# A change to a kernel

A Trainium2 kernel in Tile for eight cores. Each change is traced through the code before it is run; then its result is given, and at the end why.

## The inputs

From the reference program:

~~~python
kernel_name = 'mk_prb_d1_jaxref_r4_a31bfd'
_drawn_inputs = setup_float32
def setup_float32(seed: int=0):
    np.random.seed(seed)
    _w = jnp.asarray
    def _L0_attn_setup():
        import jax, jax.numpy as jnp
        import numpy as np
        import math
        B, L, D_MODEL = (2, 512, 256)
        NUM_HEADS = 16
        FEATURE_DIM = 16
        HEAD_DIM = D_MODEL // NUM_HEADS
        EPS = 1e-12
        def taylor_exp(x):
            d = x.shape[-1]
            r2 = math.sqrt(2.0)
            rd = math.sqrt(d)
            rrd = math.sqrt(rd)
            x2 = (x[..., :, None] * x[..., None, :]).reshape(*x.shape[:-1], d * d) / r2
            ones = jnp.ones_like(x[..., :1])
            return jnp.concatenate([ones, x / rrd, x2 / rd], axis=-1)
        key = jax.random.key(0)
        k0, k1, k2, k3, k4 = jax.random.split(key, 5)
        hidden_states = jax.random.normal(k0, (B, L, D_MODEL), dtype=jnp.float32)
        s = 1.0 / math.sqrt(D_MODEL)
        Wq = jax.random.normal(k1, (FEATURE_DIM * NUM_HEADS, D_MODEL), dtype=jnp.float32) * s
        Wk = jax.random.normal(k2, (FEATURE_DIM * NUM_HEADS, D_MODEL), dtype=jnp.float32) * s
        Wv = jax.random.normal(k3, (NUM_HEADS * HEAD_DIM, D_MODEL), dtype=jnp.float32) * s
        Wo = jax.random.normal(k4, (D_MODEL, NUM_HEADS * HEAD_DIM), dtype=jnp.float32) * s
        return {'hidden_states': hidden_states, 'Wq': Wq, 'Wk': Wk, 'Wv': Wv, 'Wo': Wo}
    _L0_attn_in = _L0_attn_setup()
    def _L0_ffn_setup():
        import jax, jax.numpy as jnp
        import numpy as np
        E = 8
        TOP_K = 2
        DIM = 256
        HID = 512
        key = jax.random.key(0)
        k1, k2, k3, k4, k5 = jax.random.split(key, 5)
        s = 0.02
        x = jax.random.normal(k1, (2, 512, DIM), dtype=jnp.float32)
        Wg = jax.random.normal(k2, (DIM, E), dtype=jnp.float32) * s
        W1 = jax.random.normal(k3, (E, DIM, HID), dtype=jnp.float32) * s
        W2 = jax.random.normal(k4, (E, DIM, HID), dtype=jnp.float32) * s
        W3 = jax.random.normal(k5, (E, HID, DIM), dtype=jnp.float32) * s
        return {'x': x, 'Wg': Wg, 'W1': W1, 'W2': W2, 'W3': W3}
    _L0_ffn_in = _L0_ffn_setup()
    _d = {'L0_attn_hidden_states': _L0_attn_in['hidden_states'], 'L0_attn_Wq': _L0_attn_in['Wq'], 'L0_attn_Wk': _L0_attn_in['Wk'], 'L0_attn_Wv': _L0_attn_in['Wv'], 'L0_attn_Wo': _L0_attn_in['Wo'], 'L0_ffn_Wg': _L0_ffn_in['Wg'], 'L0_ffn_W1': _L0_ffn_in['W1'], 'L0_ffn_W2': _L0_ffn_in['W2'], 'L0_ffn_W3': _L0_ffn_in['W3']}
    _x0 = _d['L0_attn_hidden_states']
    _d['L0_attn_hidden_states'] = jax.random.normal(jax.random.fold_in(jax.random.key(0), 1), (8, 512, 256), dtype=_x0.dtype)
    del _x0
    return _d
def setup_float32(seed=0):
    import zlib
    import numpy as np
    out = dict(_drawn_inputs(seed))
    spreads = {}
    factors = {'L0_ffn_Wg': 3.884, 'L0_ffn_W1': 3.387, 'L0_ffn_W2': 3.356, 'L0_ffn_W3': 3.354}
    for name, (base, spread) in spreads.items():
        noise = np.random.default_rng([zlib.crc32(name.encode()), seed]).standard_normal(out[name].shape)
        drawn = base * np.exp(spread * noise) if base else spread * noise
        out[name] = jnp.asarray(drawn.astype(out[name].dtype))
    for name, factor in factors.items():
        out[name] = (out[name] * factor).astype(out[name].dtype)
    return out
def setup_inputs():
    return {k: jnp.asarray(v).astype(jnp.bfloat16) for k, v in setup_float32(0).items()}
~~~

## The kernel

This version passes the check below. Lines that stand in the diff are not repeated here, as marked.

~~~python
import concourse.bass as bass
import concourse.tile as tile
from concourse import mybir
from concourse.libnrt import PhysicalAddress, get_dma_mask_from_physical, logical_to_physical_core_id
F32 = mybir.dt.float32
BF16 = mybir.dt.bfloat16
U32 = mybir.dt.uint32
AF = mybir.ActivationFunctionType
OP = mybir.AluOpType
# ... lines 10 to 15 stand in the diff
def kernel(tc: tile.TileContext, ins: dict, outs: list) -> None:
    nc = tc.nc
    x_d = ins["L0_attn_hidden_states"]
    out_d = outs[0]
    from contextlib import ExitStack
    with ExitStack() as st:
        cst = st.enter_context(tc.sbuf_pool(name="cst", bufs=1))
        wk = st.enter_context(tc.sbuf_pool(name="wk", bufs=3))
        psp = st.enter_context(tc.psum_pool(name="psp", bufs=7))
        accp = st.enter_context(tc.psum_pool(name="accp", bufs=1))
        drp = st.enter_context(tc.tile_pool(name="drp", bufs=1, space=bass.MemoryType.DRAM))
        def bank(shape, dt, name):
            return psp.tile(shape, dt, name=name, tag="ps")
        x_sb = cst.tile([128, NT, D], BF16, name="x_sb")
        xv = x_d[0].rearrange("(j p) c -> p j c", p=128)
        nc.sync.dma_start(out=x_sb[:, 0:2], in_=xv[:, 0:2])
        nc.sync.dma_start(out=x_sb[:, 2:4], in_=xv[:, 2:4])
        wraw = {}
        def load_w(eng, n):
            wraw[n] = cst.tile([128, 2, D], BF16, name=f"raw_{n}")
            eng.dma_start(out=wraw[n][:], in_=ins[f"L0_attn_{n}"][:, :].rearrange("(k p) c -> p k c", p=128))
        load_w(nc.sync, "Wq")
        load_w(nc.sync, "Wk")
        wg_sb = cst.tile([128, 2, E], BF16, name="wg_sb")
        nc.sync.dma_start(out=wg_sb[:], in_=ins["L0_ffn_Wg"][:, :].rearrange("(k p) e -> p k e", p=128))
        load_w(nc.sync, "Wv")
        w1 = cst.tile([128, E, 2, HID], BF16, name="W1")
        w2 = cst.tile([128, E, 2, HID], BF16, name="W2")
        w3 = cst.tile([128, E, 4, D], BF16, name="W3")
        def load_expert(e):
            for t, n in ((w1, "W1"), (w2, "W2"), (w3, "W3")):
                nc.sync.dma_start(out=t[:, e], in_=ins[f"L0_ffn_{n}"][e].rearrange("(k p) f -> p k f", p=128))
        for e in range(E):
            load_expert(e)
            if e == 0:
                load_w(nc.sync, "Wo")
        tiny = cst.tile([128, 1], F32, name="tiny")
        nc.vector.memset(tiny[:], 0.0)
        nc.scalar.activation(out=tiny[:], in_=tiny[:], func=AF.Silu)
        warm = cst.tile([128, 512], BF16, name="warm")
        nc.vector.memset(warm[:], 0.0)
        def keep_warm(n, rhs):
            wps = bank([128, 512], F32, "wps")
            for _ in range(n):
                nc.tensor.matmul(wps[:, :rhs.shape[-1]], lhsT=warm[:, :128], rhs=rhs, start=True, stop=True)
        ident = cst.tile([128, 128], BF16, name="ident")
        nc.gpsimd.memset(ident[:], 0.0)
        nc.gpsimd.affine_select(out=ident[:], in_=ident[:], compare_op=OP.not_equal, fill=1.0, base=0,
                                pattern=[[-1, 128]], channel_multiplier=1)
        nhalf = cst.tile([128, NT], F32, name="nhalf")
        nc.vector.memset(nhalf[:], -0.5)
        ones = cst.tile([128, 128], BF16, name="ones")
        nc.vector.memset(ones[:], 1.0)
        par_i = cst.tile([128, 2], mybir.dt.int32, name="par_i")
        nc.gpsimd.iota(par_i[:], pattern=[[16, 2]], base=0, channel_multiplier=1)
        par_j = cst.tile([128, 2], mybir.dt.int32, name="par_j")
        nc.vector.tensor_scalar(out=par_j[:], in0=par_i[:], scalar1=4, scalar2=1,
                                op0=OP.logical_shift_right, op1=OP.bitwise_and)
        par = cst.tile([128, 2], F32, name="par")
        nc.vector.tensor_scalar(out=par[:], in0=par_j[:], scalar1=-0.25, scalar2=0.25, op0=OP.mult, op1=OP.add)
        tri = cst.tile([128, 128], BF16, name="tri")
        nc.gpsimd.affine_select(out=tri[:], in_=ones[:], compare_op=OP.is_ge, fill=0.0, base=0,
                                pattern=[[1, 128]], channel_multiplier=-1)
        iota8 = cst.tile([128, NT, E], F32, name="iota8")
        nc.gpsimd.iota(iota8[:], pattern=[[0, NT], [1, E]], base=0, channel_multiplier=0,
                       allow_small_or_imprecise_dtypes=True)
        iotac = cst.tile([128, C], BF16, name="iotac")
        v17 = cst.tile([128, NT, H, DH + 1], BF16, name="v17")
        nc.vector.memset(v17[:], 1.0)
        st6 = cst.tile([128, NT, 6], F32, name="st6")
        mv = cst.tile([128, NT, 2], F32, name="mv")
        rstd = cst.tile([128, NT], F32, name="rstd")
        veps = cst.tile([128, NT], F32, name="veps")
        xn = cst.tile([128, NT, D], BF16, name="xn")
        def layernorm(hf):
            js = slice(2 * hf, 2 * hf + 2)
            a, b = 2 * hf, 2 * hf + 1
            nc.vector.bn_stats(out=st6[:, a], in_=x_sb[:, a])
            nc.vector.bn_stats(out=st6[:, b], in_=x_sb[:, b])
            nc.vector.bn_aggr(out=mv[:, a], in_=st6[:, a])
            nc.vector.bn_aggr(out=mv[:, b], in_=st6[:, b])
            nc.vector.tensor_scalar(out=veps[:, js], in0=mv[:, js, 1], scalar1=1e-5, scalar2=None, op0=OP.add)
            nc.gpsimd.tensor_tensor(out=rstd[:, js], in0=veps[:, js], in1=nhalf[:, js], op=OP.pow)
        def normalize(hf):
            for j in range(2 * hf, 2 * hf + 2):
                nc.vector.tensor_scalar(out=xn[:, j], in0=x_sb[:, j], scalar1=mv[:, j, 0:1],
                                        scalar2=rstd[:, j:j + 1], op0=OP.subtract, op1=OP.mult)
        wT = {}
        def weight_T(n, evac):
            wT[n] = cst.tile([128, 2, D], BF16, name=f"T_{n}")
            ps = bank([128, 2, 2, 128], BF16, "wtp")
# ... lines 107 to 113 stand in the diff
            for k in range(2):
                for j in range(2):
                    nc.tensor.transpose(ps[:, k, j], xn[:, 2 * hf + j, k * 128:(k + 1) * 128], ident[:])
            evac(out=xnT[:, hf].rearrange("p k t -> p (k t)"), in_=ps[:].rearrange("p k j c -> p (k j c)"))
        q2 = cst.tile([128, 2, 2, 2, 256], BF16, name="q2")
        kT = cst.tile([128, 2, 2, 256], BF16, name="kT")
        def proj(hf):
            pss = {}
            for n in ("Wq", "Wk"):
                ps = pss[n] = bank([128, 2, 256], F32, "pj")
                for m in range(2):
# ... lines 125 to 142 stand in the diff
            for i in range(2 * hf + 2):
                n0 = max(256 * hf, 128 * i)
                W = 256 * hf + 256 - n0
                att[hf, i] = (cst.tile([128, H, W], BF16, name=f"att{hf}{i}"), n0)
                lst += [(hf, i, m) for m in ((0, 1) if W == 256 else (None,))]
            return lst
        def s_unit(hf, i, m):
            a, n0 = att[hf, i]
            W = a.shape[2]
            q0 = n0 - 256 * hf
            ms = (0, 1) if m is None else (m,)
            pss = [bank([128, 512], F32, f"s{u}") for u in range(4)]
            for z, mm in enumerate(ms):
                for u in range(4):
                    r = 32 * u
                    nc.tensor.matmul(pss[u][:, z * 2 * W:(z + 1) * 2 * W],
                                     lhsT=kT[r:r + 32, i // 2, mm, (i % 2) * 128:(i % 2) * 128 + 128],
                                     rhs=q2[r:r + 32, hf, mm, :, q0:q0 + W], start=True, stop=True)
            av = a[:].rearrange("p (m u b) w -> p m u (b w)", m=2, u=4)
            for u in range(4):
                if m is None:
                    nc.scalar.activation(out=av[:, :, u], in_=pss[u][:].rearrange("p (m f) -> p m f", m=2),
                                         func=AF.Square, bias=1.0, scale=1.0)
                else:
                    nc.scalar.activation(out=av[:, m, u], in_=pss[u][:], func=AF.Square, bias=1.0, scale=1.0)
            if n0 == 128 * i:
                for h0 in range(0, 16, 4) if m is None else range(m * 8, m * 8 + 8, 4):
                    nc.gpsimd.affine_select(out=a[:, h0:h0 + 4, 0:128], in_=a[:, h0:h0 + 4, 0:128],
                                            compare_op=OP.is_ge, fill=0.0, base=0, pattern=[[0, 4], [1, 128]],
                                            channel_multiplier=-1)
        sA, sB = s_units(0), s_units(1)
        xT = cst.tile([128, 2, T], BF16, name="xT")
        cs = cst.tile([128, E], F32, name="cs")
        mcs = cst.tile([128, NT, E], F32, name="mcs")
        cen = cst.tile([128, NT, E], F32, name="cen")
        mx = cst.tile([128, NT, 8], F32, name="mx")
        mi = cst.tile([128, NT, 8], U32, name="mi")
        mif = cst.tile([128, NT, 2], F32, name="mif")
        oh = [cst.tile([128, NT, E], F32, name=f"oh{q}") for q in range(2)]
        mask = cst.tile([128, NT, E], BF16, name="mask")
        posm = cst.tile([128, NT, E], BF16, name="posm")
        dlt = cst.tile([128, NT], F32, name="dlt")
        th = cst.tile([128, NT], F32, name="th")
        wt = cst.tile([128, NT, 2], F32, name="wt")
        cb1 = cst.tile([128, NT, E], F32, name="cb1")
        cb2 = cst.tile([128, NT, E], F32, name="cb2")
        comb = cst.tile([128, NT, E], BF16, name="comb")
        slotp = cst.tile([128, 1], F32, name="slotp")
        nc.gpsimd.iota(slotp[:], pattern=[[0, 1]], base=1, channel_multiplier=1,
                       allow_small_or_imprecise_dtypes=True)
        nc.gpsimd.iota(iotac[:], pattern=[[1, C]], base=1, channel_multiplier=0,
                       allow_small_or_imprecise_dtypes=True)
        P = [cst.tile([128, E, C], BF16, name=f"P{j}") for j in range(NT)]
        def build_P(eng, j, b):
# ... lines 197 to 231 stand in the diff
                ps = bank([128, 4 * C], F32, "gp")
                for jj in range(2):
# ... lines 234 to 240 stand in the diff
        with tc.manual_schedule(engines={ET.PE, ET.DVE, ET.Activation}):
            keep_warm(4, warm[:])
            xtp = bank([128, 2, T], BF16, "xTp")
            for k in range(2):
                for j in range(NT):
                    nc.tensor.transpose(xtp[:, k, j * 128:(j + 1) * 128], x_sb[:, j, k * 128:(k + 1) * 128], ident[:])
            layernorm(0)
            layernorm(1)
            nc.scalar.copy(out=xT[:, 0], in_=xtp[:, 0])
            nc.vector.tensor_copy(out=xT[:, 1], in_=xtp[:, 1])
            weight_T("Wq", nc.scalar.copy)
            csp = bank([128, E], F32, "csp")
            for k in range(2):
                nc.tensor.matmul(csp[:], lhsT=ones[:], rhs=wg_sb[:, k], start=(k == 0), stop=(k == 1))
            weight_T("Wk", nc.scalar.copy)
            lgp = bank([128, NT * E], F32, "lgp")
            for j in range(NT):
# ... lines 258 to 269 stand in the diff
            for j in range(NT):
                nc.vector.max(out=mx[:, j], in_=cen[:, j])
            for j in range(NT):
                nc.vector.max_index(out=mi[:, j], in_max=mx[:, j], in_values=cen[:, j])
            xn_T(1, nc.scalar.copy)
            nc.vector.tensor_tensor(out=dlt[:], in0=mx[:, :, 0], in1=mx[:, :, 1], op=OP.subtract)
            nc.vector.tensor_copy(out=mif[:], in_=mi[:, :, 0:2])
# ... lines 277 to 300 stand in the diff
            nc.gpsimd.tensor_scalar(out=wt[:, :, 1], in0=th[:], scalar1=-0.5, scalar2=0.5, op0=OP.mult, op1=OP.add)
            nc.gpsimd.tensor_tensor(out=cb1[:], in0=oh[0][:], in1=wt[:, :, 0:1].to_broadcast([128, NT, E]), op=OP.mult)
            nc.gpsimd.tensor_tensor(out=cb2[:], in0=oh[1][:], in1=wt[:, :, 1:2].to_broadcast([128, NT, E]), op=OP.mult)
            nc.gpsimd.tensor_tensor(out=comb[:], in0=cb1[:], in1=cb2[:], op=OP.add)
            most = nc.values_load(cni[0:1, 0:1])
            with tc.If(most > C):
                ocomb = cst.tile([128, E, NT], F32, name="ocomb")
                ov = cst.tile([128, E, NT], F32, name="ov")
                nc.vector.tensor_scalar(out=ov[:], in0=posm[:].rearrange("p j e -> p e j"), scalar1=float(C), scalar2=None,
                                        op0=OP.is_gt)
# ... lines 311 to 329 stand in the diff
                        nc.vector.scalar_tensor_tensor(out=oacc[:, j], in0=oy[:],
# ... lines 331 to 349 stand in the diff
        def ffn_hg(hf, e):
            hp = bank([128, 4 * C], F32, "hp")
            gp = bank([128, 4 * C], F32, "gp2")
            for p, w in ((hp, w1), (gp, w2)):
                for f in range(4):
                    for k in range(2):
                        nc.tensor.matmul(p[:, f * C:(f + 1) * C], lhsT=w[:, e, k, f * 128:(f + 1) * 128],
                                         rhs=xg[hf][:, k, e], start=(k == 0), stop=(k == 1))
            sl = wk.tile([128, 4 * C], BF16, name="sl")
            nc.scalar.activation(out=sl[:], in_=hp[:], func=AF.Silu)
            act = wk.tile([128, 4, C], BF16, name="act")
            nc.vector.tensor_tensor(out=act[:].rearrange("p f c -> p (f c)"), in0=gp[:], in1=sl[:], op=OP.mult)
            act_t[hf, e] = act
        def ffn_y(hf, e):
            yps = bank([C, D], F32, "yps")
# ... lines 365 to 382 stand in the diff
            yp = bank([128, H, DH + 1], F32, "yp")
            ypf = yp[:].rearrange("p h d -> p (h d)")
            for i in range(j + 1):
                nc.tensor.matmul(ypf, lhsT=(tri if i == j else ones)[:], rhs=v17[:, i].rearrange("p h d -> p (h d)"),
                                 start=(i == 0), stop=False)
            for h in range(H):
                for i in range(j + 1):
                    a, n0 = att[hf, i]
                    nc.tensor.matmul(yp[:, h], lhsT=a[:, h, j * 128 - n0:j * 128 - n0 + 128], rhs=v17[:, i, h],
                                     start=False, stop=(h == H - 1 and i == j))
            den = wk.tile([128, H], F32, name="den")
            nc.vector.tensor_scalar(out=den[:], in0=yp[:, :, DH], scalar1=2e-12, scalar2=None, op0=OP.add)
            nc.vector.reciprocal(out=den[:], in_=den[:])
            yn = yn_t[j] = wk.tile([128, H, DH], BF16, name="yn")
            nc.vector.tensor_tensor(out=yn[:], in0=yp[:, :, 0:DH], in1=den[:].unsqueeze(2).to_broadcast([128, H, DH]),
                                    op=OP.mult)
        def av_T(j):
            tp = bank([128, 256], BF16, "ytp")
            ynf = yn_t[j][:].rearrange("p h d -> p (h d)")
            for k in range(2):
                nc.tensor.transpose(tp[:, k * 128:(k + 1) * 128], ynf[:, k * 128:(k + 1) * 128], ident[:])
            yT = yT_t[j] = wk.tile([128, 2, 128], BF16, name="yT")
# ... lines 405 to 416 stand in the diff
            every = cst.tile([128, 8, 2 * D], BF16, name="every0")
            with tc.collective(replica_groups=GROUP, shared_outs=[every[:]], sems=1) as cc:
                (recv,) = cc.sems
                cc.remote_dma_broadcast_einops(every[:], mine[:].rearrange("p j c -> p (j c)"), remote_sem=recv,
                                               repeat="R p f -> S p R f")
                cc.wait_inc(recv, 16, acquire=[every[:]])
            for j in range(2):
                nc.sync.dma_start(out=out_d[:, 128 * j:128 * j + 128, :].rearrange("r p c -> p r c"),
                                  in_=every[:, :, j * D:(j + 1) * D])
        def finish_b():
            mine = evac(1)
            every = cst.tile([128, 2, 7, D], BF16, name="every1")
            with tc.collective(replica_groups=GROUP, shared_outs=[every[:]], sems=2) as cc:
                for arm in tc.SwitchCoreId([mybir.EngineType.Pool, mybir.EngineType.SP], n=256):
                    node, first = arm.node_id_4, arm.logical - arm.logical % 8
                    dst = PhysicalAddress.from_phys(logical_to_physical_core_id(first, node), node_id=node)
                    r = arm.logical % 8
                    for j in range(2):
                        if r:
                            cc.remote_dma(every[:, j, r - 1], mine[:, j], remote_sem=cc.sems[j], pid=dst.pnc,
                                          routing_id=dst.rid,
                                          dma_engine_mask=get_dma_mask_from_physical(arm.pa.phys, dst.phys))
                    if r:
                        continue
                    cc.wait_entry_barrier(synchronizes=[every[:]])
                    for j in range(2):
                        n = sum(bin(get_dma_mask_from_physical(logical_to_physical_core_id(first + q, node), dst.phys)).count("1")
                                for q in range(1, 8))
                        r0 = 256 + 128 * j
                        cc.wait_inc(cc.sems[j], n, acquire=[every[:, j]])
                        nc.sync.dma_start(out=out_d[0, r0:r0 + 128, :], in_=mine[:, j])
                        nc.sync.dma_start(out=out_d[1:8, r0:r0 + 128, :].rearrange("r p c -> p r c"), in_=every[:, j])
        units = [(h, e) for h in range(2) for e in range(E)]
# ... lines 450 to 472 stand in the diff
                f()
            if t >= 1:
                ffn_y(*units[t - 1])
            for f in F[t][1]:
# ... lines 477 to 484 stand in the diff
        finish_b()
~~~

## The check

Each version is built for the chip and then run in the instruction-level simulator with its race detector on. The run must end, and the outputs must be finite and agree with the reference within bounds. A version can fail by a data race, a semaphore race, a deadlock, NaN or inf, wrong values, a read of memory that it has not written, or a refusal by the build. The simulator fills memory that was never written with NaN and refuses most reads of bytes that still belong to an earlier tile. Tile gives a tile its slot at its first write; tiles of one tag take their slots in the order in which the code first writes them, while other ready work may be reordered; a deadlock over slots is found when the kernel is built.

## Change 1, to the kernel above

~~~diff
--- before.py
+++ after.py
@@ -10,6 +10,7 @@
 T, D, H, DH, E, HID = 512, 256, 16, 16, 8, 512
 NT = T // 128
 C = 96
+EG = 4
 GROUP = [list(range(8))]
 def input_shard_spec():
     return {"L0_attn_hidden_states": (("core_a", "core_b", "hbm"), None, None)}
@@ -107,7 +108,11 @@
             for k in range(2):
                 for j in range(2):
                     nc.tensor.transpose(ps[:, k, j], wraw[n][:, j, k * 128:(k + 1) * 128], ident[:])
-            evac(out=wT[n][:].rearrange("p k c -> p (k c)"), in_=ps[:].rearrange("p k j c -> p (k j c)"))
+            def take(evac):
+                evac(out=wT[n][:].rearrange("p k c -> p (k c)"), in_=ps[:].rearrange("p k j c -> p (k j c)"))
+            if evac is None:
+                return take
+            take(evac)
         xnT = cst.tile([128, 2, 2, 256], BF16, name="xnT")
         def xn_T(hf, evac):
             ps = bank([128, 2, 2, 128], BF16, "xtp")
@@ -125,18 +130,24 @@
                     for k in range(2):
                         nc.tensor.matmul(ps[:, m], lhsT=wT[n][:, k, m * 128:(m + 1) * 128], rhs=xnT[:, hf, k],
                                          start=(k == 0), stop=(k == 1))
-            nc.scalar.activation(out=q2[:, hf, :, 0], in_=pss["Wq"][:], func=AF.Copy, scale=par[:, 0:1])
-            (nc.vector.tensor_copy if hf else nc.scalar.copy)(out=kT[:, hf, 0], in_=pss["Wk"][:, 0])
-            nc.scalar.activation(out=q2[:, hf, :, 1], in_=pss["Wq"][:], func=AF.Copy, scale=par[:, 1:2])
-            nc.scalar.copy(out=kT[:, hf, 1], in_=pss["Wk"][:, 1])
-        def proj_v(hf):
-            ps = bank([128, 2, 256], F32, "vp")
-            for jj in range(2):
-                for k in range(2):
-                    nc.tensor.matmul(ps[:, jj], lhsT=xnT[:, hf, k, jj * 128:(jj + 1) * 128], rhs=wT["Wv"][:, k],
-                                     start=(k == 0), stop=(k == 1))
+            def scaled(b):
+                nc.scalar.activation(out=q2[:, hf, :, b], in_=pss["Wq"][:], func=AF.Copy, scale=par[:, b:b + 1])
+            if hf:
+                scaled(0)
+                return lambda: scaled(1), [lambda: nc.vector.tensor_copy(out=kT[:, hf], in_=pss["Wk"][:])]
+            for b in range(2):
+                scaled(b)
+                nc.scalar.copy(out=kT[:, hf, b], in_=pss["Wk"][:, b])
+        vps = {}
+        def proj_v(hf, jj):
+            if jj == 0:
+                vps[hf] = bank([128, 2, 256], F32, "vp")
+            for k in range(2):
+                nc.tensor.matmul(vps[hf][:, jj], lhsT=xnT[:, hf, k, jj * 128:(jj + 1) * 128], rhs=wT["Wv"][:, k],
+                                 start=(k == 0), stop=(k == 1))
+        def evac_v(hf):
             nc.vector.tensor_copy(out=v17[:, hf * 2:hf * 2 + 2, :, 0:DH].rearrange("p j h d -> p (j h) d"),
-                                  in_=ps[:].rearrange("p j (h d) -> p (j h) d", d=DH))
+                                  in_=vps[hf][:].rearrange("p j (h d) -> p (j h) d", d=DH))
         att = {}
         def s_units(hf):
             lst = []
@@ -197,35 +208,55 @@
             es = slice(b * 4, b * 4 + 4)
             eng.tensor_tensor(out=P[j][:, es], in0=iotac[:].unsqueeze(1).to_broadcast([128, 4, C]),
                               in1=posm[:, j, es].unsqueeze(2).to_broadcast([128, 4, C]), op=OP.is_equal)
-        Pw = [cst.tile([128, E, C], BF16, name=f"Pw{j}") for j in range(2)]
-        PT = [cst.tile([C, E, 2, 128], BF16, name=f"PT{hf}") for hf in range(2)]
-        def weigh_P(j, b):
-            es = slice(b * 4, b * 4 + 4)
-            nc.gpsimd.tensor_tensor(out=Pw[j][:, es], in0=P[j][:, es],
-                                    in1=comb[:, j, es].unsqueeze(2).to_broadcast([128, 4, C]), op=OP.mult)
-        def build_PT(hf, b, ev):
-            ps = bank([C, 4, 2, 128], BF16, "ptp")
-            for e in range(4):
-                for jj in range(2):
-                    nc.tensor.transpose(ps[:, e, jj], Pw[2 * hf + jj][:, b * 4 + e], ident[:])
-            ev(out=PT[hf][:, b * 4:b * 4 + 4].rearrange("c e j t -> c (e j t)"),
-               in_=ps[:].rearrange("c e j t -> c (e j t)"))
-        pc = cst.tile([128, 2, E, 2], BF16, name="pc")
-        pc_d = drp.tile([32, 128], BF16, name="pc_d")
-        pcT = cst.tile([32, 128], BF16, name="pcT")
-        pb = cst.tile([C, 2, E * 2 * 128], BF16, name="pb")
+        ES = E - EG
+        PT = cst.tile([C, ES, 2, 128], BF16, name="PT")
+        pc = cst.tile([128, 2, ES, 2], BF16, name="pc")
+        pc_d = drp.tile([4 * ES, 128], BF16, name="pc_d")
+        pcT = cst.tile([4 * ES, 128], BF16, name="pcT")
+        pb = cst.tile([C, 2, ES * 2 * 128], BF16, name="pb")
         def bounce():
-            pcT_ps = bank([32, 128], BF16, "pcT_ps")
+            pcT_ps = bank([4 * ES, 128], BF16, "pcT_ps")
             nc.tensor.transpose(pcT_ps[:], pc[:].rearrange("p a e j -> p (a e j)"), ident[:])
             nc.vector.tensor_copy(out=pcT[:], in_=pcT_ps[:])
-            nc.scalar.dma_start(out=pc_d[:], in_=pcT[:])
+            nc.sync.dma_start(out=pc_d[:], in_=pcT[:])
             for a in range(2):
-                nc.sync.dma_start(out=pb[:, a], in_=pc_d[a * 16:a * 16 + 16, :].rearrange("r t -> (r t)").partition_broadcast(C))
-        def bounced_PT(q):
-            sl_ = slice(q * 1024, q * 1024 + 1024)
-            ptf = PT[1][:].rearrange("c e j t -> c (e j t)")[:, sl_]
-            nc.vector.tensor_scalar(out=ptf, in0=pb[:, 0, sl_], scalar1=slotp[:C], scalar2=None, op0=OP.is_equal)
-            nc.gpsimd.tensor_tensor(out=ptf, in0=ptf, in1=pb[:, 1, sl_], op=OP.mult)
+                nc.sync.dma_start(out=pb[:, a], in_=pc_d[a * 2 * ES:(a + 1) * 2 * ES, :].rearrange("r t -> (r t)").partition_broadcast(C))
+        def bounced_PT():
+            ptf = PT[:].rearrange("c e j t -> c (e j t)")
+            nc.vector.tensor_scalar(out=ptf, in0=pb[:, 0], scalar1=slotp[:C], scalar2=None, op0=OP.is_equal)
+            nc.gpsimd.tensor_tensor(out=ptf, in0=ptf, in1=pb[:, 1], op=OP.mult)
+        tq = cst.tile([128, 2, NT, E], F32, name="tq")
+        posq = cst.tile([128, NT, 2], F32, name="posq")
+        rowf = cst.tile([128, NT, 2], F32, name="rowf")
+        row = cst.tile([128, NT, 2], U32, name="row")
+        gw = cst.tile([128, NT, 2], F32, name="gw")
+        y_d = [drp.tile([(E, EG)[hf] * C, D], BF16, name=f"y_d{hf}") for hf in range(2)]
+        gat = [cst.tile([128, D], BF16, name=f"gat{i}") for i in range(8)]
+        base = cst.tile([128, NT, D], F32, name="base")
+        def rows():
+            for q in range(2):
+                nc.vector.tensor_tensor(out=tq[:, q], in0=oh[q][:], in1=posm[:], op=OP.mult)
+            nc.vector.tensor_reduce(out=posq[:].rearrange("p j q -> p q j"), in_=tq[:], axis=mybir.AxisListType.X,
+                                    op=OP.add)
+            nc.vector.scalar_tensor_tensor(out=rowf[:], in0=mif[:], scalar=float(C), in1=posq[:], op0=OP.mult, op1=OP.add)
+            for hf in range(2):
+                js = slice(2 * hf, 2 * hf + 2)
+                nc.vector.tensor_scalar(out=row[:, js], in0=rowf[:, js], scalar1=-1.0,
+                                        scalar2=float((E, EG)[hf] * C - 1), op0=OP.add, op1=OP.min)
+            nc.vector.scalar_tensor_tensor(out=gw[:], in0=posq[:], scalar=float(C), in1=wt[:], op0=OP.is_le, op1=OP.mult)
+            nc.vector.scalar_tensor_tensor(out=gw[:, 2:4], in0=mif[:, 2:4], scalar=float(EG), in1=gw[:, 2:4],
+                                           op0=OP.is_lt, op1=OP.mult)
+        def gather(hf):
+            for j in range(2 * hf, 2 * hf + 2):
+                for q in range(2):
+                    nc.gpsimd.indirect_dma_start(
+                        out=gat[2 * j + q][:], out_offset=None, in_=y_d[hf][:],
+                        in_offset=bass.IndirectOffsetOnAxis(ap=row[:, j, q:q + 1], axis=0))
+        def combine():
+            for j in range(2, 4):
+                for q in range(2):
+                    nc.vector.scalar_tensor_tensor(out=base[:, j], in0=gat[2 * j + q][:], scalar=gw[:, j, q:q + 1],
+                                                   in1=base[:, j] if q else x_sb[:, j], op0=OP.mult, op1=OP.add)
         xg = [cst.tile([128, 2, E, C], BF16, name=f"xg{hf}") for hf in range(2)]
         def dispatch(hf, b):
             for k in range(2):
@@ -234,7 +265,7 @@
                     nc.tensor.matmul(ps[:], lhsT=xn[:, 2 * hf + jj, k * 128:(k + 1) * 128],
                                      rhs=P[2 * hf + jj][:, b * 4:b * 4 + 4].rearrange("p e c -> p (e c)"),
                                      start=(jj == 0), stop=(jj == 1))
-                (nc.vector.tensor_copy if (k, (hf, b) == (0, 0), (hf, b) == (0, 1)) in ((0, 0, 1), (1, 0, 1), (1, 0, 0)) else nc.scalar.copy)(
+                (nc.vector.tensor_copy if (k, (hf, b) == (0, 0), (hf, b) == (0, 1)) in ((0, 0, 1), (1, 0, 1), (1, 0, 0), (1, 1, 0)) else nc.scalar.copy)(
                     out=xg[hf][:, k, b * 4:b * 4 + 4].rearrange("p e c -> p (e c)"), in_=ps[:])
         cni = cst.tile([128, 1], mybir.dt.int32, name="cni")
         ET = mybir.EngineType
@@ -258,12 +289,13 @@
                 for k in range(2):
                     nc.tensor.matmul(lgp[:, j * E:(j + 1) * E], lhsT=xT[:, k, j * 128:(j + 1) * 128], rhs=wg_sb[:, k],
                                      start=(k == 0), stop=(k == 1))
+            take_v = weight_T("Wv", None)
             normalize(0)
             nc.vector.tensor_copy(out=cs[:], in_=csp[:])
             nc.vector.tensor_tensor(out=mcs[:], in0=cs[:].unsqueeze(1).to_broadcast([128, NT, E]),
                                     in1=mv[:, :, 0:1].to_broadcast([128, NT, E]), op=OP.mult)
             xn_T(0, nc.scalar.copy)
-            keep_warm(1, xT[:, 0])
+            take_v(nc.scalar.copy)
             nc.vector.tensor_tensor(out=cen[:], in0=lgp[:].rearrange("p (j e) -> p j e", e=E), in1=mcs[:],
                                     op=OP.subtract)
             normalize(1)
@@ -277,24 +309,26 @@
             nc.vector.tensor_tensor(out=dlt[:], in0=dlt[:], in1=rstd[:], op=OP.mult)
             nc.scalar.activation(out=th[:], in_=dlt[:], func=AF.Tanh, scale=0.5)
             proj(0)
+            proj_v(0, 0)
             for q in range(2):
                 nc.vector.tensor_tensor(out=oh[q][:], in0=iota8[:], in1=mif[:, :, q:q + 1].to_broadcast([128, NT, E]),
                                         op=OP.is_equal)
             nc.vector.tensor_tensor(out=mask[:], in0=oh[0][:], in1=oh[1][:], op=OP.add)
+            pp = bank([128, 512], F32, "pp")
+            for j in range(NT):
+                if j % 2:
+                    nc.tensor.matmul(pp[:, j * E:(j + 1) * E], lhsT=ones[:], rhs=mask[:, j - 1], start=True, stop=False)
+                nc.tensor.matmul(pp[:, j * E:(j + 1) * E], lhsT=tri[:], rhs=mask[:, j], start=(j % 2 == 0), stop=True)
             cnp = bank([128, 2 * E], F32, "cnp")
             for hf in range(2):
                 for j in range(2):
                     nc.tensor.matmul(cnp[:, hf * E:hf * E + E], lhsT=ones[:], rhs=mask[:, 2 * hf + j],
                                      start=(j == 0), stop=(j == 1))
-            nc.vector.tensor_reduce(out=cni[:], in_=cnp[:], axis=mybir.AxisListType.X, op=OP.max)
-            pp = bank([128, 512], F32, "pp")
-            for j in range(NT):
-                if j % 2:
-                    nc.tensor.matmul(pp[:, j * E:(j + 1) * E], lhsT=ones[:], rhs=mask[:, j - 1], start=True, stop=False)
-                nc.tensor.matmul(pp[:, j * E:(j + 1) * E], lhsT=tri[:], rhs=mask[:, j], start=(j % 2 == 0), stop=True)
             nc.vector.tensor_tensor(out=posm[:], in0=pp[:, :NT * E].rearrange("p (j e) -> p j e", e=E), in1=mask[:],
                                     op=OP.mult)
-            keep_warm(2, xT[:, 0])
+            nc.vector.tensor_reduce(out=cni[:], in_=cnp[:], axis=mybir.AxisListType.X, op=OP.max)
+            proj_v(0, 1)
+            take_q1, take_k1 = proj(1)
             for j in range(2):
                 build_P(nc.vector, j, 0)
             nc.gpsimd.tensor_scalar(out=wt[:, :, 0], in0=th[:], scalar1=0.5, scalar2=0.5, op0=OP.mult, op1=OP.add)
@@ -311,19 +345,18 @@
                 nc.vector.tensor_tensor(out=ocomb[:], in0=ov[:], in1=comb[:].rearrange("p j e -> p e j"), op=OP.mult)
                 oacc = cst.tile([128, NT, D], F32, name="oacc")
                 nc.vector.memset(oacc[:], 0.0)
+                ohp, ogp, oy = bank([128, T], F32, "ohp"), bank([128, T], F32, "ogp"), bank([128, D], F32, "oy")
                 with tc.For_i(0, E, 1) as ei:
                     oact = wk.tile([128, 4, T], BF16, name="oact", tag="oact", bufs=1)
                     for f in range(4):
-                        hp, gp = bank([128, T], F32, "ohp"), bank([128, T], F32, "ogp")
-                        for p, w in ((hp, w1), (gp, w2)):
+                        for p, w in ((ohp, w1), (ogp, w2)):
                             for k in range(2):
                                 nc.tensor.matmul(p[:], lhsT=w[:, bass.ds(ei, 1), k, f * 128:(f + 1) * 128].rearrange("p e f -> p (e f)"),
                                                  rhs=xnT[:, :, k], start=(k == 0), stop=(k == 1))
                         osl = wk.tile([128, T], BF16, name="osl", tag="osl")
-                        nc.scalar.activation(out=osl[:], in_=hp[:], func=AF.Silu)
-                        nc.vector.tensor_tensor(out=oact[:, f], in0=gp[:], in1=osl[:], op=OP.mult)
+                        nc.scalar.activation(out=osl[:], in_=ohp[:], func=AF.Silu)
+                        nc.vector.tensor_tensor(out=oact[:, f], in0=ogp[:], in1=osl[:], op=OP.mult)
                     for j in range(NT):
-                        oy = bank([128, D], F32, "oy")
                         for f in range(4):
                             nc.tensor.matmul(oy[:], lhsT=oact[:, f, j * 128:(j + 1) * 128],
                                              rhs=w3[:, bass.ds(ei, 1), f].rearrange("p e c -> p (e c)"), start=(f == 0), stop=(f == 3))
@@ -331,19 +364,19 @@
                                                        scalar=ocomb[:, bass.ds(ei, 1), j:j + 1].rearrange("p e j -> p (e j)"),
                                                        in1=oacc[:, j], op0=OP.mult, op1=OP.add)
                 nc.vector.tensor_tensor(out=x_sb[:], in0=x_sb[:], in1=oacc[:], op=OP.add)
-            for j in range(2):
-                build_P(nc.vector, j, 1)
+            evac_v(0)
+            build_P(nc.vector, 0, 1)
             dispatch(0, 0)
-            weight_T("Wv", nc.scalar.copy)
+            build_P(nc.vector, 1, 1)
             s_unit(*sA[0])
+            take_q1()
+            take_k1[0]()
             for b in range(2):
                 for j in range(2, 4):
                     build_P(nc.vector, j, b)
-        for b in range(2):
-            for j in range(2):
-                weigh_P(j, b)
+            rows()
         for a, src in enumerate((posm, comb)):
-            nc.gpsimd.tensor_copy(out=pc[:, a].rearrange("p e j -> p j e"), in_=src[:, 2:4])
+            nc.gpsimd.tensor_copy(out=pc[:, a].rearrange("p e j -> p j e"), in_=src[:, 2:4, EG:])
         acc = [None, None]
         act_t = {}
         y_t = {}
@@ -365,18 +398,29 @@
             act = act_t[hf, e]
             for f in range(4):
                 nc.tensor.matmul(yps[:], lhsT=act[:, f], rhs=w3[:, e, f], start=(f == 0), stop=(f == 3))
-            ysb = wk.tile([C, D], BF16, name="ysb")
+            if t_gathered(hf, e):
+                pair = e // 2
+                if e % 2 == 0:
+                    y_t[hf, pair] = cst.tile([C, 2, D], BF16, name=f"y{hf}{pair}")
+                ysb = y_t[hf, pair][:, e % 2]
+            else:
+                y_t[hf, e] = wk.tile([C, D], BF16, name="ysb")
+                ysb = y_t[hf, e][:]
             if e % 2:
-                nc.scalar.copy(out=ysb[:], in_=yps[:])
+                nc.scalar.copy(out=ysb, in_=yps[:])
             else:
-                nc.vector.tensor_copy(out=ysb[:], in_=yps[:])
-            y_t[hf, e] = ysb
+                nc.vector.tensor_copy(out=ysb, in_=yps[:])
+            if t_gathered(hf, e) and e % 2:
+                nc.sync.dma_start(out=y_d[hf][(e - 1) * C:(e + 1) * C, :].rearrange("(e c) d -> c e d", c=C),
+                                  in_=y_t[hf, pair][:])
+        def t_gathered(hf, e):
+            return hf == 0 or e < EG
         def ffn_scatter(hf, e):
-            if e == 0:
-                acc[hf] = accp.tile([128, 2, D], F32, name="acc", tag="acc")
+            if t_gathered(hf, e):
+                return
             for j2 in range(2):
-                nc.tensor.matmul(acc[hf][:, j2], lhsT=PT[hf][:, e, j2], rhs=y_t[hf, e][:],
-                                 start=(e == 0 and j2 == 0), stop=(e == E - 1 and j2 == 1))
+                nc.tensor.matmul(acc[1][:, j2], lhsT=PT[:, e - EG, j2], rhs=y_t[hf, e][:],
+                                 start=False, stop=(e == E - 1 and j2 == 1))
         yn_t, yT_t = {}, {}
         def av_mm(j):
             hf = j // 2
@@ -405,12 +449,24 @@
             nc.vector.tensor_copy(out=yT[:].rearrange("p k n -> p (k n)"), in_=tp[:])
         def av_o(j):
             yT = yT_t[j]
-            for k in range(2):
-                nc.tensor.matmul(acc[j // 2][:, j % 2], lhsT=yT[:, k], rhs=wT["Wo"][:, k], start=False, stop=False)
+            if j == 0:
+                acc[0] = bank([128, 2, D], F32, "acc0")
+            if j == 2:
+                acc[1] = accp.tile([128, 2, D], F32, name="acc", tag="acc")
+            for k in range(2):
+                nc.tensor.matmul(acc[j // 2][:, j % 2], lhsT=yT[:, k], rhs=wT["Wo"][:, k],
+                                 start=(k == 0 and j in (0, 2)), stop=(k == 1 and j == 1))
+            if j == 1:
+                nc.vector.tensor_tensor(out=base[:, 0:2], in0=acc[0][:], in1=x_sb[:, 0:2], op=OP.add)
         def evac(hf):
             mine = cst.tile([128, 2, D], BF16, name=f"mine{hf}")
             for j in range(2):
-                nc.vector.tensor_tensor(out=mine[:, j], in0=acc[hf][:, j], in1=x_sb[:, 2 * hf + j], op=OP.add)
+                if hf:
+                    nc.vector.tensor_tensor(out=mine[:, j], in0=acc[hf][:, j], in1=base[:, 2 * hf + j], op=OP.add)
+                else:
+                    for q in range(2):
+                        nc.vector.scalar_tensor_tensor(out=mine[:, j] if q else base[:, j], in0=gat[2 * j + q][:],
+                                                       scalar=gw[:, j, q:q + 1], in1=base[:, j], op0=OP.mult, op1=OP.add)
             return mine
         def finish_a():
             mine = evac(0)
@@ -450,23 +506,21 @@
         S = sA[1:] + sB
         F = {t: [[], []] for t in range(16)}
         U = lambda n: [lambda: s_unit(*S[n])]
-        U = lambda n: [lambda: s_unit(*S[n])]
-        F[0] = [U(0), [lambda: dispatch(0, 1), lambda: proj(1), lambda: build_PT(0, 0, nc.vector.tensor_copy)]]
-        F[1] = [[lambda: build_PT(0, 1, nc.vector.tensor_copy)], [lambda: proj_v(0)]]
-        F[2] = [U(1), [lambda: proj_v(1), lambda: weight_T("Wo", nc.vector.tensor_copy)]]
-        F[3] = [U(2), [bounce]]
-        F[4] = [U(3), [lambda: av_mm(0)]]
-        F[5] = [[lambda: av_T(0)], [lambda: dispatch(1, 0)]]
-        F[6] = [U(4), [lambda: av_mm(1), lambda: av_o(0)]]
-        F[7] = [[lambda: dispatch(1, 1)], [lambda: bounced_PT(0), lambda: av_T(1)]]
-        F[8] = [U(5), [lambda: av_o(1), lambda: bounced_PT(1)]]
-        F[9] = [U(6), []]
-        F[10] = [U(7), []]
-        F[11] = [U(8), []]
-        F[12] = [[], [lambda: av_mm(2)]]
-        F[13] = [[lambda: av_T(2)], [lambda: av_mm(3)]]
-        F[14] = [[lambda: av_o(2)], [lambda: av_T(3)]]
-        F[15] = [[lambda: av_o(3)], []]
+        F[0] = [U(0), [lambda: dispatch(0, 1)]]
+        F[1] = [U(1), [lambda: proj_v(1, 0), lambda: proj_v(1, 1), lambda: evac_v(1)]]
+        F[2] = [U(2), [lambda: weight_T("Wo", nc.vector.tensor_copy), bounce]]
+        F[3] = [U(3), [lambda: av_mm(0)]]
+        F[4] = [U(4), [lambda: av_T(0), lambda: dispatch(1, 0)]]
+        F[5] = [U(5), [lambda: av_mm(1), lambda: av_o(0)]]
+        F[6] = [U(6), [lambda: av_T(1)]]
+        F[7] = [U(7), [lambda: av_o(1), lambda: dispatch(1, 1)]]
+        F[8] = [U(8), [lambda: gather(0), bounced_PT]]
+        F[10] = [[], [lambda: av_mm(2)]]
+        F[11] = [[lambda: av_T(2)], [finish_a]]
+        F[12] = [[], [lambda: av_mm(3), lambda: gather(1)]]
+        F[13] = [[lambda: av_o(2)], [lambda: av_T(3)]]
+        F[14] = [[lambda: av_o(3)], []]
+        F[15] = [[], [combine]]
         for t, (hf, e) in enumerate(units):
             ffn_hg(hf, e)
             for f in F[t][0]:
@@ -477,8 +531,6 @@
                 f()
             if t >= 2:
                 ffn_scatter(*units[t - 2])
-            if t == 9:
-                finish_a()
         ffn_y(*units[15])
         ffn_scatter(*units[14])
         ffn_scatter(*units[15])
~~~

### Trace

1. The diff, hunk by hunk.
 - `EG = 4` is added.
 - `weight_T` may return `take`, deferring the PSUM read.
 - `proj(1)` returns its late evacuations. `proj_v` splits by `jj` over `vps[hf]`, with `evac_v` separate.
 - `Pw`, `weigh_P` and `build_PT` go. `PT`, `pc`, `pc_d`, `pcT` and `pb` shrink to `ES` = 4 experts.
 - `rows`, `gather`, `combine`, DRAM `y_d` (768 and 384 rows) and tiles `gat`, `base`, `gw`, `row` are new.
 - One dispatch evacuation moves to VectorE.
 - In the scheduled block `pp` goes before `cnp`, and `proj(1)` comes early. The overflow loop uses three banks declared outside it.
 - `ffn_y` stores pairs to `y_d`; `ffn_scatter` serves only half 1, experts 4 to 7.
 - `av_o` opens the accumulators; `evac` and the schedule `F` are rewritten; `finish_a` moves to t=11.

2. `weight_T("Wv", None)`: does the inner `evac` parameter break the test `if evac is None`? The test uses the outer name and `take` uses its own. `take_v(nc.scalar.copy)` is written before `proj_v(0, 0)`, so `wT["Wv"]` has a writer before its first read. `wraw["Wv"]` is loaded at the top.

3. `proj`. Half 0 keeps scaled(0), kT 0, scaled(1), kT 1. Half 1 issues `scaled(0)`, then `take_q1()` and `take_k1[0]()` after `s_unit(*sA[0])`. `kT[:, hf]` is [128,2,256], matching `pss["Wk"]`. The first reader of half 1 is the first unit of `sB`. `sA` has 3 units (m=0, m=1, None) and `sB` has 2+2+2+1 = 7, so `S` has 9, and `U(0)`..`U(8)` stand at t=0..8. `U(2)` is `sB[0]` at t=2, after both takes.

4. `vps`: `jj`=0 starts and ends, then `jj`=1 starts in the same bank. The Trainium skill's PSUM page says a starting matmul clears bits, not data, so columns 0 to 255 survive. `evac_v(0)` reads after both; `evac_v(1)` follows at t=1. `av_mm(0)` at t=3 needs only half 0, and `av_mm(2)` at t=10 needs half 1.

5. Slots in the fixed-order block: seven banks of tag `ps`. The opening wants xTp, Wq, csp, Wk, lgp, Wv, xtp: seven, with `wps` having no reader. The eighth, the second xtp, needs one of the earlier banks released, for example xTp, whose copies stand earlier on ScalarE and VectorE and need no later bank. Later `vps[0]`, pp, cnp and two `pj` of half 1 make five, while the half-0 `pj` pair is released by ScalarE copies issued before. In the If: `vps[0]` and two `pj` are held, plus ohp, ogp, oy = 6. After it `evac_v(0)` frees one; `dispatch(0, 0)` takes two; `s_unit` takes 4 beside the held pair, 6, and needs a gp bank freed only if more than one is open. The k=0 gp is read by ScalarE, the k=1 gp by VectorE before `build_P(nc.vector, 1, 1)`. No cycle.

6. The three overflow banks are first written inside `tc.For_i`, though declared outside. Does reuse race? Per f, PE writes `ohp`, ScalarE reads it, PE writes the next: tracked accesses of one tile, ordered by Tile, and the back edge is a full barrier. `oy` is likewise read by VectorE before the next j. Whether some core takes the branch depends on counts against 96; either way `x_sb` is updated before `base` reads it.

7. `pp` before `cnp`: groups j run in sequence, odd j starting on `ones`, then `tri`. Values are unchanged.

8. `rows`. `tq` = one-hot times `posm`; the reduction over X gives [128,2,4], matching `posq` seen as p q j. Positions are 1..256, exact in bf16. `rowf` = 96·expert + position; minus 1 gives expert 0, position 1 → row 0; expert 7, position 96 → 767, equal to the cap 768−1. Position 120 of expert 2 gives row 311, another expert's row, finite, with `gw` zero through `is_le`. Half 1, expert 6 is capped to 383, with `gw` zeroed by `is_lt` against 4. Nothing leaves the tensor. `wt` is written on GpSimd, with its second column before the If and `rows()` after, so Tile's dependency orders it.

9. `y_d` writers: `out=y_d[hf][(e - 1) * C:(e + 1) * C, :]` at odd e, so e=1 covers rows 0..191 and e=7 covers 576..767. Row order (e c) equals 96·e + c, agreeing with slot c+1 from `iotac` base 1. `ffn_y(0,7)` runs at t=8, before `F[8][1]` issues `gather(0)`. `ffn_y(1,3)` runs at t=12, before `F[12][1]` issues `gather(1)`. All rows are written; empty slots give zero. Does anything order the indirect read behind the stores? The Trainium skill's DMA page says one queue does not order two DMAs and only the completion semaphore does. Here `y_d` is a Tile tile, its read AP is the whole tile, and Tile makes the read wait for all stores to that tile written earlier. Key collision in `y_t`: half 1 uses pairs 0, 1 and experts 4..7; half 0 uses 0..3. None.

10. `bounce`: `pc` is 2·4·2 = 16 columns, `pcT` 16 rows, `pb[:, a]` takes rows 8a..8a+7, 1024 elements. Row a·8+e·2+j matches `PT` order (e j t). The source slice `[:, 2:4, EG:]` fits. `bounced_PT` at t=8 precedes the scatter at t=14.

11. Accumulators. `acc[0]`: j=0,k=0 starts at t=5, j=1 follows at t=7 on cleared bits, so it overwrites, then adds; VectorE reads into `base[:, 0:2]`. It holds one `ps` bank from t=5 to 7, leaving six for `s_unit` (4) and hp/gp; its release needs `av_T(1)`, at t=6, which gets freed banks. `acc[1]`: `av_o(2)` starts at t=13, `av_o(3)` at t=14, then `ffn_scatter(1,4)` at the end of t=14 with `start=False`. The old start in the scatter is thus replaced. The last stop is e=7, j2=1. `evac(1)` adds `base[:, 2:4]`, written by `combine` at t=15 from `gat[4..7]`.

12. `evac(0)` at t=11: q=0 updates `base`, q=1 writes `mine`. `base` dates from t=7, `gat[0..3]` from `gather(0)`. `finish_a` still precedes `finish_b`; `gather(1)` on GpSimd behind it waits at most for peers whose `finish_a` does not depend on that gather.

13. Legality: `gat` bf16, `gw` fp32 [128,1], `base` fp32, all SBUF; the indirect DMA is issued from GpSimd, as the Trainium skill's DMA page requires. Space: removed about 13 KiB (Pw 3, PT 6, pb 4), added about 14.3 KiB; growth is small. `dispatch(1, 0)` at t=4 and `(1, 1)` at t=7 precede units 8 and 12.

14. No fault was found. The riskiest new access is the indirect read of `y_d`, closed by Tile's tracking of that tile with all stores written earlier; next is the overflow loop's outside-declared banks, closed by the count of six. The forecast is a pass.

Verdict before the run: it passes the check (chance of passing: 77 in 100).

### Result

The version passed the check.

## Why change 1 passed

A near version deadlocked:

~~~text
concourse.bass_interp.DeadlockException: Deadlock detected!
Tile ohp_412 (needed by I-392, BassTileConditionalBlock from kernel.py::340) is waiting for a slot of tag 'ps' of pool 'psp' (bufs=7); only 3 of that tag's slots are held (by pj_367, pj_372, vp_345), but this control-flow block can't start until as many are free as its body uses.
If the tiles on a line above must be live at the same time, raise bufs= for their tag or give some of them another tag.
Core 0, ins I-473, InstTensorCopy from kernel.py::149 deadlocked waiting for instruction I-392, BassTileConditionalBlock from kernel.py::340 to start in instruction I-473
[cut]
~~~

From that version to this one:

~~~diff
--- before.py
+++ after.py
@@ -346,17 +346,16 @@
                 oacc = cst.tile([128, NT, D], F32, name="oacc")
                 nc.vector.memset(oacc[:], 0.0)
+                ohp, ogp, oy = bank([128, T], F32, "ohp"), bank([128, T], F32, "ogp"), bank([128, D], F32, "oy")
                 with tc.For_i(0, E, 1) as ei:
                     oact = wk.tile([128, 4, T], BF16, name="oact", tag="oact", bufs=1)
                     for f in range(4):
-                        hp, gp = bank([128, T], F32, "ohp"), bank([128, T], F32, "ogp")
-                        for p, w in ((hp, w1), (gp, w2)):
+                        for p, w in ((ohp, w1), (ogp, w2)):
                             for k in range(2):
                                 nc.tensor.matmul(p[:], lhsT=w[:, bass.ds(ei, 1), k, f * 128:(f + 1) * 128].rearrange("p e f -> p (e f)"),
                                                  rhs=xnT[:, :, k], start=(k == 0), stop=(k == 1))
                         osl = wk.tile([128, T], BF16, name="osl", tag="osl")
-                        nc.scalar.activation(out=osl[:], in_=hp[:], func=AF.Silu)
-                        nc.vector.tensor_tensor(out=oact[:, f], in0=gp[:], in1=osl[:], op=OP.mult)
+                        nc.scalar.activation(out=osl[:], in_=ohp[:], func=AF.Silu)
+                        nc.vector.tensor_tensor(out=oact[:, f], in0=ogp[:], in1=osl[:], op=OP.mult)
                     for j in range(NT):
-                        oy = bank([128, D], F32, "oy")
                         for f in range(4):
                             nc.tensor.matmul(oy[:], lhsT=oact[:, f, j * 128:(j + 1) * 128],
~~~

The place most easily broken is PSUM tag `ps` (bufs=7) at `tc.If(most > C)`. The change moves `proj_v(0, ...)` and `proj(1)` ahead of the block but leaves their readers `evac_v(0)`, `take_q1()` and `take_k1[0]()` behind it, so one `vp` and two `pj` banks are held across it, and four are free.

The message states the rule: a control-flow block "can't start until as many are free as its body uses". In the near version the body called `bank` for `ohp` and `ogp` in each of four `f` trips and for `oy` in each of four `j` trips: twelve tiles. The message prints no required number, only that three held slots were too many. The block waited for slots, and the copy I-473 (kernel.py::149 is the `tensor_copy` of `evac_v`, here `evac_v(0)`) waited for the block, so nothing could release them.

The line `ohp, ogp, oy = bank(...), bank(...), bank(...)` before `tc.For_i` makes it three tiles for all trips: 3 + 3 = 6 of 7. Reuse of each bank is ordered by Tile's dependencies.

The kernel before the change had the same twelve in-loop calls and passed, so the block's need is not simply the number of calls: it cannot exceed the tag's seven slots. It was protected because its `pj`, `pp` and `cnp` readers stood before the block, and `proj(1)` and `proj_v` came after it.

The trace in hindsight. The forecast was right. Step 5 decided it: "`vps[0]` and two `pj` are held, plus ohp, ogp, oy = 6" names the same three held tiles as the near version's message. It did not state the rule that the whole block waits until its body's slots are free; the message supplies that. Step 6 covers the reuse of the three banks across trips. The recounted figures (nine units in `S`, row 311, cap 383, 13 KiB removed, about 14.3 KiB added) hold.

The result settles the doubt in step 9 over the `y_d` stores and the indirect read in the simulator, and the slot order in steps 5 and 11 at the build. Whether the overflow branch was taken is not printed. A chip run: not run.

To carry over. When a change moves PSUM producers ahead of a Tile `If` but leaves their readers behind it, add the slots held across the block to those its body uses, taking every `bank` call in its unrolled loops, up to the tag's `bufs`, as a safe upper count, and compare the sum with `bufs`.
